# A change to a kernel

A Trainium2 kernel in raw Bass. Each change is traced through the code before it is run; then its result is given, and at the end why.

## The reference

~~~python
import numpy as np
import jax
import jax.numpy as jnp
def _softmax(x, axis=-1):
    return jax.nn.softmax(x, axis=axis)
def _gelu(x):
    return jax.nn.gelu(x, approximate=True)
def _silu(x):
    return jax.nn.silu(x)
def _sigmoid(x):
    return jax.nn.sigmoid(x)
def _layernorm(x, axis=-1, eps=1e-05):
    m = jnp.mean(x, axis=axis, keepdims=True)
    v = jnp.var(x, axis=axis, keepdims=True)
    return (x - m) / jnp.sqrt(v + eps)
def _scatter_add(tgt, idx, src, axis=0):
    return tgt.at[idx].add(src)
def _segment_sum(src, seg, n):
    return jax.ops.segment_sum(src, seg, n)
kernel_name = 'mk_macaron_d1_jaxref_r8_ac37a9'
def setup_inputs(seed: int=0):
    np.random.seed(seed)
    _w = jnp.asarray
    def _L0_attn_setup():
        import jax, jax.numpy as jnp
        import numpy as np
        D_MODEL = 128
        NUM_HEADS = 16
        D_K = D_MODEL // NUM_HEADS
        BATCH, SEQ = (2, 256)
        key = jax.random.key(seed)
        k = jax.random.split(key, 5)
        std = np.sqrt(2.0 / (D_MODEL + D_MODEL)).astype(np.float32)
        return {'x': jax.random.normal(k[0], (BATCH, SEQ, D_MODEL), dtype=jnp.float32), 'WQ': jax.random.normal(k[1], (D_MODEL, D_MODEL), dtype=jnp.float32) * std, 'WK': jax.random.normal(k[2], (D_MODEL, D_MODEL), dtype=jnp.float32) * std, 'WV': jax.random.normal(k[3], (D_MODEL, D_MODEL), dtype=jnp.float32) * std, 'WO': jax.random.normal(k[4], (D_MODEL, D_MODEL), dtype=jnp.float32) * std}
    _L0_attn_in = _L0_attn_setup()
    def _L0_ffn_setup():
        import jax, jax.numpy as jnp
        import numpy as np
        B, T, D, H, E, TOPK = (2, 256, 128, 256, 8, 2)
        key = jax.random.key(seed)
        ks = jax.random.split(key, 5)
        s_in = 1.0 / np.sqrt(D)
        s_hid = 1.0 / np.sqrt(H)
        return {'x': jax.random.normal(ks[0], (B, T, D), dtype=jnp.float32), 'gate_w': jax.random.normal(ks[1], (E, D), dtype=jnp.float32) * s_in, 'w1': jax.random.normal(ks[2], (E, H, D), dtype=jnp.float32) * s_in, 'w2': jax.random.normal(ks[3], (E, D, H), dtype=jnp.float32) * s_hid, 'w3': jax.random.normal(ks[4], (E, H, D), dtype=jnp.float32) * s_in}
    _L0_ffn_in = _L0_ffn_setup()
    _d = {'L0_attn_x': _L0_attn_in['x'], 'L0_attn_WQ': _L0_attn_in['WQ'], 'L0_attn_WK': _L0_attn_in['WK'], 'L0_attn_WV': _L0_attn_in['WV'], 'L0_attn_WO': _L0_attn_in['WO'], 'L0_ffn_gate_w': _L0_ffn_in['gate_w'], 'L0_ffn_w1': _L0_ffn_in['w1'], 'L0_ffn_w2': _L0_ffn_in['w2'], 'L0_ffn_w3': _L0_ffn_in['w3']}
    _x0 = _d['L0_attn_x']
    _d['L0_attn_x'] = jax.random.normal(jax.random.fold_in(jax.random.key(seed), 1), (16, 256, 128), dtype=_x0.dtype)
    del _x0
    return _d
def reference(L0_attn_x, L0_attn_WQ, L0_attn_WK, L0_attn_WV, L0_attn_WO, L0_ffn_gate_w, L0_ffn_w1, L0_ffn_w2, L0_ffn_w3):
    def _L0_attn_ref(x, WQ, WK, WV, WO):
        import jax, jax.numpy as jnp
        import numpy as np
        D_MODEL = 128
        NUM_HEADS = 16
        D_K = D_MODEL // NUM_HEADS
        BATCH, SEQ = (2, 256)
        B, S, E = x.shape
        mask = jnp.where(jnp.triu(jnp.ones((S, S), dtype=bool), k=1), -jnp.inf, 0.0).astype(x.dtype)
        def heads(W):
            return (x @ W).reshape(B, S, NUM_HEADS, D_K).transpose(0, 2, 1, 3)
        Q, K, V = (heads(WQ), heads(WK), heads(WV))
        score = jnp.einsum('bhqd,bhkd->bhqk', Q, K) / jnp.sqrt(jnp.asarray(D_K, x.dtype))
        score = score + mask
        score = score - jnp.max(score, axis=-1, keepdims=True)
        score = jnp.exp(score)
        score = score / jnp.sum(score, axis=-1, keepdims=True)
        out = jnp.einsum('bhqk,bhkd->bhqd', score, V)
        out = out.transpose(0, 2, 1, 3).reshape(B, S, E)
        return out @ WO
    def _L0_ffn_ref(x, gate_w, w1, w2, w3):
        import jax, jax.numpy as jnp
        import numpy as np
        B, T, D, H, E, TOPK = (2, 256, 128, 256, 8, 2)
        b, t, d = x.shape
        flat = x.reshape(-1, d)
        probs = jax.nn.softmax(flat @ gate_w.T, axis=-1)
        weights, idx = jax.lax.top_k(probs, TOPK)
        weights = weights / jnp.sum(weights, axis=-1, keepdims=True)
        combine = jnp.sum(jax.nn.one_hot(idx, E, dtype=flat.dtype) * weights[..., None], axis=1)
        h1 = jnp.einsum('nd,ehd->neh', flat, w1)
        h3 = jnp.einsum('nd,ehd->neh', flat, w3)
        y = jnp.einsum('neh,edh->ned', jax.nn.silu(h1) * h3, w2)
        out = jnp.einsum('ned,ne->nd', y, combine)
        return out.reshape(b, t, d)
    x = L0_attn_x
    x = x + 0.5 * _L0_ffn_ref(_layernorm(x, axis=-1), L0_ffn_gate_w, L0_ffn_w1, L0_ffn_w2, L0_ffn_w3)
    x = x + _L0_attn_ref(_layernorm(x, axis=-1), L0_attn_WQ, L0_attn_WK, L0_attn_WV, L0_attn_WO)
    x = x + 0.5 * _L0_ffn_ref(_layernorm(x, axis=-1), L0_ffn_gate_w, L0_ffn_w1, L0_ffn_w2, L0_ffn_w3)
    return x
_drawn_inputs = setup_inputs
def setup_inputs(seed=0):
    import zlib
    import numpy as np
    out = dict(_drawn_inputs(seed))
    spreads = {}
    factors = {}
    for name, (base, spread) in spreads.items():
        noise = np.random.default_rng([zlib.crc32(name.encode()), seed]).standard_normal(out[name].shape)
        drawn = base * np.exp(spread * noise) if base else spread * noise
        out[name] = jnp.asarray(drawn.astype(out[name].dtype))
    for name, factor in factors.items():
        out[name] = (out[name] * factor).astype(out[name].dtype)
    return out
~~~

## The kernel

This version passes the check below. Parts that the changes do not touch are left out, as marked.

~~~python
import struct
from contextlib import ExitStack
import numpy as np
import concourse.bass as bass
from concourse import mybir
F32 = mybir.dt.float32
F16 = mybir.dt.float16
BF16 = mybir.dt.bfloat16
I32 = mybir.dt.int32
ALU = mybir.AluOpType
ACT = mybir.ActivationFunctionType
AX = mybir.AxisListType
P = 128
D = 128
SEQ = 256
HEADS, DK = 16, 8
E, HID = 8, 256
TILES = 4
GTOK = TILES * P
CHUNKS = E * HID // P
LAG = 3
HG = 4
PAIRS = 8
HALF = 64
WSCALE = 256.0
EPS = 1e-5
NEG = -1.0e30
MLIMIT = 60000.0
SM_SCALE = DK ** -0.5
# ... lines 30 to 37 stand in the diff
NT = tuple((2 * n * P + E * (SLOTS - 1)) // SLOTS for n in RT)
NTMAX = max(NT)
RTMAX = max(RT)
ETILES = RTMAX * P // SLOTS
Y_TILE = tuple(sum(NT[:s]) for s in range(SETS))
U_TILE = Y_TILE
U_SECOND = U_TILE[SECOND]
U_DENSE = sum(NT)
U_END = U_DENSE + E * BLOCKS
A_TILE = tuple(sum(RT[:s]) for s in range(SETS))
D_H = 2
D_HID = 4
D_Y = 2
D_IO = 4
D_YG = 4
D_XT = 6
D_YW = 2
D_S = 1
D_ST = 1
D_PT = 4
D_O = 1
def freed(n):
    return n + 1
def done(n, depth=0):
    return n + 1 + depth
def build_macaron(nc, x_in, w_up1, w_up3, w_down, w_small, out, batches):
    groups = batches * SEQ // GTOK
    assert groups == GROUPS and batches == 2 * GROUPS
# ... lines 66 to 70 left out
    with ctx:
        def sb(name, shape, dt):
            return ctx.enter_context(nc.sbuf_tensor(name, shape, dt))
# ... lines 74 to 80 left out
        w2h = sb("w2h", [P, CHUNKS * D], F16)
        w2l = sb("w2l", [P, CHUNKS * D], F16)
        NSMALL = 4 * D + E
        wsh = sb("wsh", [P, NSMALL], F16)
        wsl = sb("wsl", [P, NSMALL], F16)
        wsmall_f = sb("wsmall_f", [P, NSMALL], F32)
        ident = sb("ident", [P, P], F32)
        ident_h = sb("ident_h", [P, P], F16)
        ident_b = sb("ident_b", [P, P], BF16)
        causal = sb("causal", [P, 4, P], BF16)
        causal_t = sb("causal_t", [P, 4, P], BF16)
        rank = sb("rank", [P, ALL, E], F32)
        earlier = sb("earlier", [P, P], BF16)
        ones_b = sb("ones_b", [P, P], BF16)
        zeros = sb("zeros", [P, 2 * D], F16)
        bounds = sb("bounds", [P, E, ETILES], F32)
        before = sb("before", [P, E, E], F32)
        tile_no = sb("tile_no", [P, NTMAX, E - 1], F32)
        stats = sb("stats", [P, TILES, 6], F32)
        meanvar = sb("meanvar", [P, TILES, 2], F32)
        var_eps = sb("var_eps", [P, TILES], F32)
        minus_half = sb("minus_half", [P, TILES], F32)
        rstd = sb("rstd", [P, TILES], F32)
# ... lines 104 to 114 stand in the diff
        xth = sb("xth", [P, 2, 2, GTOK], F16)
        logit = sb("logit", [P, ALL, E], F32)
        masked = sb("masked", [P, ALL, E], F32)
        score = sb("score", [P, ALL, E], F32)
        hot1 = sb("hot1", [P, ALL, E], F32)
        hot2 = sb("hot2", [P, ALL, E], F32)
        comb = sb("comb", [P, DT, E], F32)
        top = sb("top", [P, 6, ALL], F32)
        chosen = sb("chosen", [P, RTMAX + 1, E], BF16)
        over = sb("over", [P, E, ETILES], F32)
        ntiles = sb("ntiles", [P, E], F32)
        shares = sb("shares", [P, E, E], F32)
        start = sb("start", [P, E], F32)
        passed = sb("passed", [P, NTMAX, E - 1], F32)
        expert = sb("expert", [P, NTMAX], F32)
        woffset = sb("woffset", [P, SETS, NTMAX + 1], I32)
        place = sb("place", [P, RTMAX, E], F32)
        rowf = sb("rowf", [P, 2, RTMAX], F32)
        row = sb("row", [P, SETS, 2, RTMAX], I32)
        weight = sb("weight", [P, 2, 2, ALL], F32)
        yg = sb("yg", [P, D_YG, 2, D], F32)
        qksplit = sb("qksplit", [P, 2, 4, GTOK], F16)
        zc = sb("zc", [P, 2, 2, PAIRS, GTOK], F16)
# ... lines 138 to 162 left out
        silu = part_of(D_H, [2 * SLOTS], F32)
        prod = part_of(D_H, [2 * SLOTS], F32)
# ... lines 165 to 168 left out
        xt_first = part_of(D_XT, [2, SLOTS])
        xt_second = qksplit[:, :, :, :].rearrange("p a b c -> p (a b c)")[:, 0:D_XT * 2 * SLOTS]\
            .rearrange("p (n a b) -> p n a b", n=D_XT, a=2)
# ... lines 172 to 183 left out
        x_loaded = [sem(f"x_loaded{g}") for g in range(GROUPS)]
# ... lines 185 to 188 left out
        consts = sem("consts")
# ... lines 190 to 199 left out
        rg_ready = sem("rg_ready")
# ... lines 201 to 208 left out
        hi_done = sem("hi_done")
# ... lines 210 to 230 left out
        zeroed = [sem(f"zeroed{k}") for k in range(SETS)]
        scattered = [sem(f"scattered{k}") for k in range(SETS)]
        xt_loaded = [sem(f"xt_loaded{k}") for k in range(2 * D_XT)]
# ... lines 234 to 285 left out
        def x_place(s, i):
            k = Y_TILE[s] + i - (U_SECOND if s >= SECOND else 0)
            ring, first = (xt_second, D_XT) if s >= SECOND else (xt_first, 0)
            return ring[:, k % D_XT], xt_loaded[first + k % D_XT], k // D_XT
        def tile_before(s, i):
            k = Y_TILE[s] + i - D_XT
            return None if k < (U_SECOND if s >= SECOND else 0) else k
# ... lines 293 to 295 left out
        GATHERS = ([(0, t, k) for t in range(RT[0]) for k in range(2)],
                   [(s, t, k) for s in (3, 4) for t in range(RT[s]) for k in range(2)])
# ... lines 298 to 301 left out
        def add_units(b):
            tiles = [EARLY + 2 * b + v for v in (0, 1)]
            return [(1 if t < R0[2] else 2, t - R0[1 if t < R0[2] else 2]) for t in tiles]
        def b_ok(b):
            return not isinstance(b, int) or b < batches
        def G_ok(g):
            return not isinstance(g, int) or g < groups
        AHEAD = 4
        def score_bank(b, q, u):
            k = AHEAD + u
            seq, pos = (b + 1, q + 1) if k < PAIRS else (b + 2, q + 2)
            return None if isinstance(seq, int) and seq >= batches else (seq, pos, k % PAIRS)
        def score_banks(n):
            return B_S if n % 2 == 0 else B_ST
        def m1_use(b):
            return 5 * b - 1
        def max_use(b):
            return m1_use(b) + 2
        M1_TAIL = m1_use(batches)
        @block.sync
        def _(sp):
            xv = x_in.rearrange("(t p) d -> p t d", p=P)
            Xv = X[:, :].rearrange("p (t d) -> p t d", d=D)
            for g in range(groups):
                sp.dma_start(Xv[:, g * TILES:(g + 1) * TILES, :], xv[:, g * TILES:(g + 1) * TILES, :])\
                    .then_inc(x_loaded[g], 16)
                if g == 0:
                    sp.dma_start(wsmall_f[:, :], w_small).then_inc(small_loaded, 16)
# ... lines 330 to 342 stand in the diff
                    sp.wait_ge(h3_ready, done(tile_before(s, i)))
                sp.dma_start_transpose(x, sorted_x[s][i * SLOTS:(i + 1) * SLOTS, :]).then_inc(loaded, 16)
            def store(s, i):
                y, _ = y_place(s, i)
                sp.wait_ge(y_copied, done(Y_TILE[s] + i, D_Y))
                sp.dma_start(sorted_y[s][i * SLOTS:(i + 1) * SLOTS, :].rearrange("(u p) d -> p u d", p=P), yb[:, y])\
                    .then_inc(y_stored[y], 16)
            def keep_products(g, par):
                hold(sp, m0_freed, m0_use(g, 2) + 1)
                for half in range(2):
                    if not isinstance(g, int) or g > 1:
                        hold(sp, zc_done[half], 48 * (g - 1))
                sp.dma_start(qk_rows[par], qksplit[:, par]).then_inc(qk_stored, 16)
            def stack(g, par, half):
                hold(sp, qk_stored, 16 * (g + 1))
                if not isinstance(g, int) or g > 1:
                    hold(sp, st_ready, done(PAIRS * (2 * g - 3) + 4 * half + 3))
                src = qk_rows[par].rearrange("(h i) c t -> i c h t", i=2 * DK)
                pairs = slice(4 * half, 4 * half + 4)
                for r, parts in enumerate((slice(1, 3), slice(1, 4, 2), slice(0, 3, 2))):
                    for side in range(2):
                        part = (parts.start, (parts.start + (parts.step or 1)))[side]
                        sp.dma_start(zc[r:P:8, par, side, pairs, :], src[:, part, pairs, :])\
                            .then_inc(zc_done[half], 16)
            def place_max(b, q):
                hold(sp, m1_freed, (max_use(b - 1) + 1) if not isinstance(b, int) or b > 0 else 1)
                e = q % 2
                for a in range(2):
                    r = HALF * (a + 1) - 1
                    sp.dma_start(zc[r:r + 1, (q // 2) % 2, 0, :, e * SEQ:(e + 1) * SEQ],
                                 negmax_t[a:HEADS:2, q % 2, :]).then_inc(m_placed, 16)
            def step(b, q, G):
                fresh = q % 2 == 1 and G_ok(G + 2)
                if fresh:
                    keep_products(G + 2, (q // 2) % 2)
                if b_ok(b + 1):
                    place_max(b + 1, q + 1)
                if fresh:
                    for half in range(2):
                        stack(G + 2, (q // 2) % 2, half)
            def experts(tiles, beside=None, first_loads=lambda s, i: -D_XT):
                for k in range(-D_XT, len(tiles)):
                    for j, (s, i) in enumerate(tiles):
                        if max(j - D_XT, first_loads(s, i)) == k:
# ... lines 387 to 392 stand in the diff
                        beside(k)
                for tile in tiles[-LAG:]:
                    store(*tile)
            def first_groups(k):
                if k == U_SECOND - LAG - 1:
                    keep_products(0, 0)
                if k == U_SECOND - LAG:
                    sp.wait_ge(consts, CONSTS)
                    for half in range(2):
                        stack(0, 0, half)
            def second_set(s, i):
                return Y_TILE[s] - 2 + i // 3 if s > 0 else -D_XT
            experts([(s, i) for s in range(SECOND) for i in range(NT[s])], first_groups, second_set)
            keep_products(1, 1)
            place_max(0, 0)
            for half in range(2):
                stack(1, 1, half)
            for b in range(batches):
                step(b, b % 4, b // 2)
                if b in (2, 4):
                    fill(2 + b // 2)
            experts([(s, i) for s in (3, 4) for i in range(NT[s])])
            ov = out.rearrange("(t p) d -> p t d", p=P)
            def finished(t, n):
                sp.dma_start(ov[:, t:t + n, :], Xv[:, t:t + n, :]).then_inc(out_done, 16)
            def dense_finished(m):
                sp.wait_ge(y_added, done(E * m + E - 1, D_Y))
                finished(D0 + 2 * m, 2)
            def routed_finished(s, t, n):
                sp.wait_ge(x_sum, 2 * (A_TILE[s] + t + n))
                finished(R0[s] + t, n)
            for t in range(0, 12, TILES):
                routed_finished(3, t, TILES)
            dense_finished(0)
            routed_finished(3, 12, TILES)
            routed_finished(4, 0, TILES)
            dense_finished(1)
            routed_finished(4, 4, TILES)
            routed_finished(4, 8, 2)
            dense_finished(2)
            sp.wait_ge(out_done, 16 * 10)
        @block.gpsimd
        def _(pool):
            ps = nc.gpsimd
            ps.memset(zeros[:, :], 0.0).then_inc(consts, 1)
            ps.memset(minus_half[:, :], -0.5).then_inc(consts, 1)
            ps.memset(ident[:, :], 0.0).then_inc(consts, 1)
            pool.wait_ge(consts, 3)
            ps.affine_select(out=ident[:, :], in_=ident[:, :], compare_op=ALU.not_equal, fill=1.0, base=0,
                             pattern=[[-1, P]], channel_multiplier=1).then_inc(consts, 1)
            pool.wait_ge(consts, 4)
            ps.tensor_copy(ident_h[:, :], ident[:, :]).then_inc(consts, 1)
            ps.tensor_copy(ident_b[:, :], ident[:, :]).then_inc(consts, 1)
            def routing_constants():
                ps.iota(rank[:, :, :], pattern=[[0, ALL], [-1, E]], base=E, channel_multiplier=0,
                        allow_small_or_imprecise_dtypes=True).then_inc(consts, 1)
                ps.memset(ones_b[:, :], 1.0).then_inc(consts, 1)
                ps.memset(earlier[:, :], 1.0).then_inc(consts, 1)
                ps.memset(chosen[:, RTMAX, :], 0.0).then_inc(consts, 1)
                ps.memset(before[:, :, :], 1.0).then_inc(consts, 1)
                ps.iota(bounds[:, :, :], pattern=[[0, E], [SLOTS, ETILES]], base=0, channel_multiplier=0,
                        allow_small_or_imprecise_dtypes=True).then_inc(consts, 1)
                ps.iota(tile_no[:, :, :], pattern=[[1, NTMAX], [0, E - 1]], base=0, channel_multiplier=0,
                        allow_small_or_imprecise_dtypes=True).then_inc(consts, 1)
                pool.wait_ge(consts, 13)
                ps.affine_select(out=earlier[:, :], in_=earlier[:, :], compare_op=ALU.is_ge, fill=0.0,
                                 base=-1, pattern=[[1, P]], channel_multiplier=-1).then_inc(consts, 1)
                ps.affine_select(out=before[:, :, :], in_=before[:, :, :], compare_op=ALU.is_ge, fill=0.0,
                                 base=-1, pattern=[[1, E], [-1, E]], channel_multiplier=0).then_inc(consts, 1)
            def masks():
                ps.memset(causal[:, :, :], 0.0).then_inc(consts, 1)
                ps.memset(causal_t[:, :, :], 0.0).then_inc(consts, 1)
                pool.wait_ge(consts, 21)
                ps.affine_select(out=causal[:, :, :], in_=causal[:, :, :], compare_op=ALU.is_ge, fill=NEG,
                                 base=0, pattern=[[0, 4], [-1, P]], channel_multiplier=1).then_inc(consts, 1)
                ps.affine_select(out=causal_t[:, :, :], in_=causal_t[:, :, :], compare_op=ALU.is_ge, fill=NEG,
                                 base=0, pattern=[[0, 4], [1, P]], channel_multiplier=-1).then_inc(consts, 1)
            ONES = struct.unpack("<f", struct.pack("<HH", 0x3C00, 0x3C00))[0]
            def key_columns():
                pool.wait_ge(w_lo, 13)
                for par in range(2):
                    for side, value in ((0, 0.0), (1, ONES)):
                        ps.memset(zc[:, par, side].rearrange("p a b -> p (a b)").bitcast(F32), value)\
                            .then_inc(consts, 1)
            def value_columns():
                ps.memset(vaug[:, :], 0.0).then_inc(vaug_set, 1)
                pool.wait_ge(vaug_set, 1)
                ps.memset(vaug[:, :, :, :, DK:DK + 1], 1.0).then_inc(vaug_set, 1)
            def layer_norm(n):
                hold(pool, ln_mean, TILES * (n + 1))
                ps.tensor_scalar(var_eps[:, :], meanvar[:, :, 1], EPS, None, ALU.add).then_inc(eps_added, 1)
                pool.wait_ge(eps_added, done(n))
                ps.tensor_tensor(rstd[:, :], var_eps[:, :], minus_half[:, :], ALU.pow).then_inc(rstd_done, 1)
            def route_norm(s, g, buf):
                n = GROUPS * s + g
                hold(pool, r_mean, TILES * (n + 1))
                ps.tensor_scalar(r_var_eps[:, buf, :], r_meanvar[:, buf, :, 1], EPS, None, ALU.add)\
                    .then_inc(r_eps_added, 1)
                if s == 0:
                    ps.tensor_scalar(r_shift[:, buf, :], r_meanvar[:, buf, :, 0], -1.0, None, ALU.mult)\
                        .then_inc(r_shift_made, 1)
                pool.wait_ge(r_eps_added, done(n))
                ps.tensor_tensor(r_rstd[:, buf, :], r_var_eps[:, buf, :], minus_half[:, :], ALU.pow)\
                    .then_inc(r_rstd_done, 1)
                if s == 0:
                    pool.wait_ge(r_rstd_done, done(n))
                    pool.wait_ge(r_shift_made, n + 1)
                    ps.tensor_tensor(r_shift[:, buf, :], r_shift[:, buf, :], r_rstd[:, buf, :], ALU.mult)\
# ... lines 501 to 506 stand in the diff
                    pool.wait_ge(xs_lo, GROUPS * (s // SECOND) + -(-(R0[s] + RT[s]) // TILES))
                    pool.wait_ge(zeroed[s], 16)
                for k in ks:
                    if pace is not None:
                        pace(2 * t + k)
                    ps.indirect_dma_start(
                        out=sorted_x[s],
                        out_offset=bass.IndirectOffsetOnAxis(ap=row[:, s, k, t:t + 1], axis=0),
                        in_=xs[:, R0[s] + t, :], in_offset=None).then_inc(scattered[s], 16)
            def gather(s, t, ks=range(2)):
                if t == 0 and 0 in ks:
                    for y in range(D_IO):
                        pool.wait_ge(y_stored[y], 16 + 16 * stores(s, y))
                a = A_TILE[s] + t
                if a >= D_YG:
                    pool.wait_ge(x_sum, 2 * (a - D_YG + 1))
                for k in ks:
                    ps.indirect_dma_start(
                        out=yg[:, a % D_YG, k, :], out_offset=None, in_=sorted_y[s],
                        in_offset=bass.IndirectOffsetOnAxis(ap=row[:, s, k, t:t + 1], axis=0))\
# ... lines 527 to 536 stand in the diff
            key_columns()
            layer_norm(0)
            value_columns()
            layer_norm(1)
            masks()
            for t in range(EARLY - R0[1]):
                gather(1, t)
            def clamp(b, q):
                hold(pool, m_combined, done(b))
                ps.tensor_scalar(negmax_h[:, q % 2],
                                 negmax[:, q % 2].rearrange("p h a s -> p s (h a)")[:, 0:2, :],
                                 -MLIMIT, MLIMIT, ALU.max, ALU.min).then_inc(clamp_done, 1)
            def step(b, q, G, scores=True, ln=True, gathers=(), route=None, scatters=(None, ())):
                first, moments = scatters
                for slot in range(PAIRS):
                    if slot == 3 and scores:
                        clamp(b + 1, q + 1)
                    if slot == 2 and q % 2 == 0 and ln:
                        layer_norm(G + 2)
                    if gathers and slot in (0, 1, 4, 5):
                        batch_pace(b, slot)
                        gather(*gathers[slot // 4], [slot % 2])
                    if slot == 1 and route is not None:
                        route_norm(1, *route)
                    for n, u in enumerate(moments):
                        if u == slot:
                            batch_pace(b, u)
                            scatter(3, (first + n) // 2, ks=[(first + n) % 2])
# ... lines 565 to 573 left out
            route_norm(1, GROUPS - 1, GROUPS % 2)
            assert sent == 2 * RT[3]
            for d in range(2 * RT[4]):
                pool.wait_ge(hi_done, done(U_TILE[3] + LAG + 6 * d // 10, D_H))
                scatter(4, d // 2, ks=[d % 2])
            for d, (s, t, k) in enumerate(GATHERS[1]):
                pool.wait_ge(y_ready, done(gather_unit(1, d), D_HID))
                gather(s, t, [k])
        @block.scalar
        def _(act):
            s_ = nc.scalar
            act.sem_inc(silu_done, D_H)
            act.sem_inc(hi_done, D_H)
            act.sem_inc(y_copied, D_Y)
            for q in range(D_IO):
                act.sem_inc(y_stored[q], 16)
            act.sem_inc(exp_done, D_ST)
            act.sem_inc(o_copied, D_O)
            act.wait_ge(small_loaded, 16)
            s_.activation(wsh[:, :], wsmall_f[:, :], ACT.Copy, scale=WSCALE).then_inc(w_hi, 1)
            def x_high(use, par):
                act.wait_ge(m0_ready, done(use))
                s_.activation(xh[:, par, :], bank[:, B_M0, :], ACT.Copy).then_inc(m0_hi, 1)
            def normalise_first(g):
                act.wait_ge(r_scaled, g + 1)
                if g >= 2:
# ... lines 600 to 606 stand in the diff
                    act.wait_ge(r_xn_first, TILES * (g + 1))
                else:
                    act.wait_ge(r_xn_done, TILES * (g + 1))
                s_.activation(xs[:, bass.ds(TILES * g, TILES), 0:D], r_xn[:, g % 2], ACT.Copy)\
                    .then_inc(xs_hi, 1)
            def transposed_first(g):
                act.wait_ge(rt_ready, g + 1)
                if g >= 2:
                    act.wait_ge(rg_ready, g - 1)
                s_.activation(xth[:, g % 2].rearrange("p a b -> p (a b)"), rt_bank(g), ACT.Copy)\
                    .then_inc(rt_copied, 1)
            def transposed(g):
                act.wait_ge(m0_ready, done(m0_route(g)))
                s_.activation(xth[:, 0].rearrange("p a b -> p (a b)"), bank[:, B_M0, :].bitcast(F16),
                              ACT.Copy).then_inc(m0_freed, 1)
            def tanh(n, t0, count):
                act.wait_ge(gate_diff, n + 1)
                s_.activation(top[:, 5, t0:t0 + count], top[:, 4, t0:t0 + count], ACT.Tanh, scale=0.5 / WSCALE)\
                    .then_inc(gate_tanh, 1)
            def block_copy(m):
                act.wait_ge(t_ready, done(m))
                if m >= 2:
                    act.wait_ge(h3_ready, done(block_end(m - 2)))
                s_.activation(xd[:, m % 2].rearrange("p a b -> p (a b)"), t_bank, ACT.Copy)\
                    .then_inc(t_copied, 1)
            def hidden(n):
                act.wait_ge(h1_ready, done(n))
                act.wait_ge(prod_done, freed(n))
                s_.activation(silu[:, n % D_H], bank[:, B_H1 + n % 2, :], ACT.Silu, scale=1.0 / WSCALE)\
                    .then_inc(silu_done, 1)
            def hidden_high(n):
                act.wait_ge(prod_done, done(n, D_H))
                act.wait_ge(y_ready, freed(n))
                s_.activation(hidh[:, n % D_HID], prod[:, n % D_H], ACT.Copy).then_inc(hi_done, 1)
# ... lines 641 to 652 left out
            def y_weigh(m, e):
# ... lines 654 to 657 left out
                for u in range(2):
                    s_.activation(yw[:, n % D_YW, u * D:(u + 1) * D], y_half(U_DENSE + n)[:, u * D:(u + 1) * D],
                                  ACT.Copy, scale=comb[:, 2 * m + u, e:e + 1]).then_inc(y_weighted, 1)
# ... lines 661 to 675 left out
            def weight_high(k):
                for n, w in enumerate((w1h, w3h, w2h)):
                    act.wait_ge(w_loaded[3 * k + n], 16)
                    s_.activation(w[:, k * 512:(k + 1) * 512], wstage[:, 3 * k + n, :], ACT.Copy,
                                  scale=WSCALE).then_inc(w_hi, 1)
            for g in range(GROUPS):
# ... lines 682 to 687 left out
            transposed_first(GROUPS - 1)
            weight_high(2)
            weight_high(3)
            for s in range(SECOND):
                tanh(s, R0[s], RT[s])
            for i in range(LAG):
                ahead(i, 0, U_SECOND)
            def q_high(G, par):
                act.wait_ge(m0_ready, done(m0_use(G, 1)))
                s_.activation(qksplit[:, par, 1, :], bank[:, B_M0, :], ACT.Copy, scale=1.0 / WSCALE)\
                    .then_inc(m0_hi, 1)
            def k_high(G, par):
                act.wait_ge(m0_ready, done(m0_use(G, 2)))
                s_.activation(qksplit[:, par, 2, :], bank[:, B_M0, :], ACT.Copy, scale=1.0 / WSCALE)\
                    .then_inc(m0_hi, 1)
            def v_copy(G, par):
                act.wait_ge(m0_ready, done(m0_use(G, 3)))
                s_.activation(vaug[:, par, :, :, 0:DK],
                             bank[:, B_M0, :].rearrange("p (t h d) -> p t h d", t=TILES, d=DK),
                             ACT.Copy, scale=1.0 / WSCALE).then_inc(m0_freed, 1)
# ... lines 708 to 720 left out
            def step(b, q, G, prev=True, route=None):
                for u in range(PAIRS):
# ... lines 723 to 726 left out
                    s_.activation(pt[:, hg, (u % 2) * 768:(u % 2 + 1) * 768].rearrange("p (a n) -> p a n", a=2),
                                  bank[:, B_ST:B_ST + 2, 0:384], ACT.Exp, scale=SM_SCALE).then_inc(exp_done, 1)
# ... lines 729 to 737 left out
                    if b == ROUTED and u == 7:
                        tanh(3, R0[3], RT[3])
# ... lines 740 to 780 left out
            def last_group(slot):
                if slot == 3:
                    tanh(4, R0[4], RT[4])
                if slot == 4:
                    rows_high(1, GROUPS - 1)
                if slot == 7:
                    transposed(GROUPS - 1)
# ... lines 788 to 798 left out
        def _(dve):
            v_ = nc.vector
            dve.sem_inc(prod_done, D_H)
            dve.sem_inc(lo_done, D_H)
# ... lines 803 to 825 left out
            def row_stats(g, buf, tiles):
                for t in tiles:
                    v_.bn_stats(r_stats[:, buf, t, :], x_tile(TILES * g + t)).then_inc(r_stated, 1)
            def row_means(s, g, buf):
                for t in range(TILES):
                    hold(dve, r_stated, TILES * (GROUPS * s + g) + t + 1)
                    v_.bn_aggr(r_meanvar[:, buf, t, :], r_stats[:, buf, t, :]).then_inc(r_mean, 1)
            def normalise_rows(g, buf, tiles=range(TILES)):
                dve.wait_ge(r_rstd_done, done(GROUPS + g))
                dve.wait_ge(xs_lo, GROUPS + g)
                for t in tiles:
                    v_.tensor_scalar(r_xn[:, g % 2, t, :], x_tile(TILES * g + t),
                                     r_meanvar[:, buf, t, 0:1], r_rstd[:, buf, t:t + 1], ALU.subtract, ALU.mult)\
                        .then_inc(r_xn_done, 1)
            def rows_low(s, g):
                dve.wait_ge(xs_hi, GROUPS * s + g + 1)
# ... lines 842 to 844 left out
            def logits_first(g):
                dve.wait_ge(rg_ready, g + 1)
# ... lines 847 to 853 left out
            def statistics(s, g, buf):
                row_stats(g, buf, range(TILES))
                row_means(s, g, buf)
# ... lines 857 to 872 left out
            def second(t0, n, s=None):
# ... lines 874 to 877 left out
                if s is not None:
                    routed = slice(R0[s], R0[s] + RT[s])
                    v_.tensor_tensor(chosen[:, RTMAX - RT[s]:RTMAX, :], hot1[:, routed, :], hot2[:, routed, :],
# ... lines 881 to 883 left out
            def places(s):
                n = RT[s]
# ... lines 886 to 897 left out
            def rows_of_tokens(s):
                n = RT[s]
                dve.wait_ge(m0_freed, M0_SUMS[s] + 1)
                for k, hot in enumerate((hot1, hot2)):
                    link(v_.tensor_tensor(score[:, 0:n, :], hot[:, R0[s]:R0[s] + n, :], place[:, 0:n, :], ALU.mult))
# ... lines 903 to 925 left out
            def low_part(n):
                q = n % D_HID
                dve.wait_ge(hi_done, done(n, D_H))
                dve.wait_ge(y_ready, freed(n))
                v_.tensor_tensor(hidl[:, q], prod[:, n % D_H], hidh[:, q], ALU.subtract)\
                    .then_inc(lo_done, 1)
            def product(n):
                dve.wait_ge(h3_ready, done(n))
                dve.wait_ge(silu_done, done(n, D_H))
                dve.wait_ge(hi_done, freed(n))
                dve.wait_ge(lo_done, freed(n))
                v_.scalar_tensor_tensor(prod[:, n % D_H], bank[:, B_H3 + n % 2, :], 1.0 / WSCALE,
                                        silu[:, n % D_H], ALU.mult, ALU.mult).then_inc(prod_done, 1)
            def add(s, t):
                a = A_TILE[s] + t
                buf, tile = a % D_YG, R0[s] + t
                dve.wait_ge(gathered[buf], 32 * (a // D_YG + 1))
                for k in range(2):
                    v_.scalar_tensor_tensor(x_tile(tile), yg[:, buf, k, :],
                                            weight[:, s // SECOND, k, tile:tile + 1],
# ... lines 946 to 951 left out
                    dve.wait_ge(y_added, done(n - 1, D_Y))
                tiles = x_tile(D0 + 2 * m, 2)
                v_.tensor_tensor(tiles, yw[:, n % D_YW, :], tiles, ALU.add).then_inc(y_added, 1)
            def units(n0, n1, beside=None):
                for n in range(n0, n1):
                    product(n)
                    low_part(n - 1)
                    if beside:
                        beside(n - LAG)
            def dense(beside):
                for m in range(BLOCKS):
                    for e in range(E):
                        n = U_DENSE + E * m + e
                        if n + LAG < U_END:
                            product(n + LAG)
                        if n + LAG - 1 < U_END:
                            low_part(n + LAG - 1)
                        weighted_add(m, e)
                        beside(n)
            def weight_low(k):
                cols = slice(k * 512, (k + 1) * 512)
                for n, (hi, lo) in enumerate(((w1h, w1l), (w3h, w3l), (w2h, w2l))):
# ... lines 974 to 987 stand in the diff
                    dve.wait_ge(rg_copied, 2)
                    dve.wait_ge(consts, 15)
                    highest(0, RT[0])
                    second(0, RT[0], 0)
                if g == 6:
                    dve.wait_ge(rg_copied, 5)
# ... lines 994 to 999 stand in the diff
                if g == 5:
                    tile_experts(0)
                if g == 6:
                    places(1)
                    rows_of_tokens(1)
            weight_low(0)
            logits_first(GROUPS - 2)
            weight_low(1)
            logits_first(GROUPS - 1)
            tile_experts(1)
            weight_low(2)
            weight_low(3)
            dve.wait_ge(rg_copied, GROUPS)
            highest(R0[2], RT[2])
            second(R0[2], RT[2], 2)
            weights(0, 0, R0[0], RT[0])
            weights(1, 0, R0[1], RT[1])
            places(2)
            rows_of_tokens(2)
            tile_experts(2)
            weights(2, 0, R0[2], RT[2])
            product(0)
# ... lines 1022 to 1058 left out
            def step(b, q, G, prev=True, adds=(), route=None, buf=None):
                odd = q % 2 == 1
                for k in range(PAIRS):
# ... lines 1062 to 1092 left out
                    if b == ROUTED:
                        if k == 2:
                            dve.wait_ge(m0_freed, m0_route(3) + 2)
                            highest(R0[3], RT[3])
                        if k == 5:
                            second(R0[3], RT[3], 3)
                    if b == ROUTED + 1:
# ... lines 1100 to 1105 left out
                        if k == 7:
                            weights(3, 1, R0[3], RT[3])
# ... lines 1108 to 1171 left out
            dve.wait_ge(m0_freed, m0_route(GROUPS - 2) + 2)
            highest(R0[4], RT[4])
            o_norm(batches, M1_TAIL, 0)
            second(R0[4], RT[4], 4)
# ... lines 1176 to 1184 left out
            statistics(1, GROUPS - 1, GROUPS % 2)
            def last_group(unit):
# ... lines 1187 to 1190 left out
                if slot == 4:
                    normalise_rows(GROUPS - 1, GROUPS % 2)
                if slot == 5:
                    tile_experts(4)
                    weights(4, 1, R0[4], RT[4])
                if slot == 6:
                    rows_low(1, GROUPS - 1)
                if slot == 9:
                    logits(GROUPS - 1)
                if slot == 10:
                    dve.wait_ge(m0_freed, m0_route(GROUPS - 1) + 2)
# ... lines 1202 to 1212 left out
        def _(pe):
# ... lines 1214 to 1250 left out
            def gate_first(g):
# ... lines 1252 to 1254 left out
                gates(rg_bank(g), g % 2).then_inc(rg_ready, 1)
            def transpose_rows(g, halves=range(2)):
                if 0 in halves:
                    pe.wait_ge(xs_hi, GROUPS + g + 1)
                    pe.wait_ge(m0_freed, m0_route(g))
                if 1 in halves:
                    pe.wait_ge(xs_lo, GROUPS + g + 1)
# ... lines 1262 to 1267 left out
            def sums(s):
                n = RT[s]
# ... lines 1270 to 1293 left out
            def weight_columns(s, count=None):
# ... lines 1295 to 1298 left out
                base = Y_TILE[s] - (U_SECOND if s >= SECOND else 0)
# ... lines 1300 to 1330 left out
            def down(n, offset):
# ... lines 1332 to 1334 left out
                pe.wait_ge(hi_done, done(n, D_H))
# ... lines 1336 to 1342 left out
                pe.wait_ge(lo_done, done(n, D_H))
# ... lines 1344 to 1349 left out
            def tile_down(s, i):
                if s == SECOND and i == 1:
# ... lines 1352 to 1383 left out
            pe.wait_ge(consts, 6)
            pe.wait_ge(w_lo, 1)
            transpose_first(0)
            for g in range(1, GROUPS):
                if g == 3:
                    pe.wait_ge(consts, 15)
# ... lines 1390 to 1394 left out
            gate_first(GROUPS - 1)
# ... lines 1396 to 1398 left out
            pe.wait_ge(rg_copied, GROUPS)
# ... lines 1400 to 1581 left out
            def last_group(slot):
                if slot == 3:
                    sums(4)
                if slot == 7:
                    transpose_rows(GROUPS - 1)
                if slot == 9:
                    gate(GROUPS - 1)
# ... lines 1589 to 1613 left out
~~~

## The check

Each version is built for the chip and then run in the instruction-level simulator with its race detector on. The run must end, and the outputs must be finite and agree with the reference within bounds. A version can fail by a data race, a semaphore race, a deadlock, NaN or inf, wrong values, a read of memory that it has not written, or a refusal by the build. The simulator fills memory that was never written with NaN and refuses most reads of bytes that still belong to an earlier tile.

## Change 1, to the kernel above

~~~diff
--- before.py
+++ after.py
@@ -30,8 +30,8 @@
 SLOTS = 256
 GROUPS = 8
 ALL = GROUPS * TILES
-R0 = (0, 8, 19, 0, 16)
-RT = (8, 11, 13, 16, 10)
+R0 = (0, 8, 18, 0, 16)
+RT = (8, 10, 14, 16, 10)
 SETS, SECOND = 5, 3
 D0, DT = 26, 6
 BLOCKS = DT // 2
@@ -104,11 +104,11 @@
         xn = sb("xn", [P, TILES, D], F32)
         xh = sb("xh", [P, 2, GTOK], F16)
         xl = sb("xl", [P, 2, GTOK], F16)
-        r_stats = sb("r_stats", [P, 4, TILES, 6], F32)
-        r_meanvar = sb("r_meanvar", [P, 4, TILES, 2], F32)
-        r_var_eps = sb("r_var_eps", [P, 4, TILES], F32)
-        r_rstd = sb("r_rstd", [P, 4, TILES], F32)
-        r_shift = sb("r_shift", [P, 4, TILES], F32)
+        r_stats = sb("r_stats", [P, GROUPS, TILES, 6], F32)
+        r_meanvar = sb("r_meanvar", [P, GROUPS, TILES, 2], F32)
+        r_var_eps = sb("r_var_eps", [P, GROUPS, TILES], F32)
+        r_rstd = sb("r_rstd", [P, GROUPS, TILES], F32)
+        r_shift = sb("r_shift", [P, GROUPS, TILES], F32)
         r_xn = sb("r_xn", [P, 2, TILES, D], F32)
         warm = sb("warm", [P, 2], F32)
         xs = sb("xs", [P, ALL, 2 * D], F16)
@@ -330,13 +330,13 @@
             def fill(k):
                 sp.dma_start(sorted_x[k].rearrange("(t p) d -> p t d", p=P),
                              zeros[:, :].unsqueeze(1).broadcast_to([P, rows[k] // P, 2 * D])).then_inc(zeroed[k], 16)
+            sp.wait_ge(consts, 1)
+            fill(0)
             for m in range(4):
                 for n, w in enumerate((w_up1, w_up3, w_down)):
                     sp.dma_start(wstage[:, 3 * m + n, :], w[:, m * 512:(m + 1) * 512])\
                         .then_inc(w_loaded[3 * m + n], 16)
-            sp.wait_ge(consts, 1)
-            for k in range(SECOND):
-                fill(k)
+            fill(1)
             def load(s, i):
                 x, loaded, _ = x_place(s, i)
                 if tile_before(s, i) is not None:
@@ -387,6 +387,8 @@
                             if i == 0:
                                 sp.wait_ge(scattered[s], 16 * 2 * RT[s])
                             load(s, i)
+                            if s == 0 and i == D_XT - 1:
+                                fill(2)
                     if k >= LAG:
                         store(*tiles[k - LAG])
                     if beside:
@@ -501,6 +503,12 @@
                         .then_inc(r_scaled, 1)
             def batch_pace(b, u):
                 pool.wait_ge(st_ready, done(PAIRS * b + u))
+            def head_pace(n):
+                if 4 <= n <= 12 and n % 2 == 0:
+                    pool.wait_ge(rg_ready, 2 + n // 2)
+            def unit_pace(n):
+                if n >= 4 and n % 2 == 0:
+                    pool.wait_ge(hi_done, done((n - 4) * 2 // 3, D_H))
             def scatter(s, t, pace=None, ks=range(2)):
                 if t == 0 and 0 in ks:
                     pool.wait_ge(rows_done, s + 1)
@@ -527,10 +535,13 @@
                         .then_inc(gathered[a % D_YG], 16)
             routing_constants()
             for g in range(GROUPS):
-                route_norm(0, g, g % 4)
-            for s in range(SECOND):
-                for t in range(RT[s]):
-                    scatter(s, t)
+                route_norm(0, g, g)
+            for t in range(RT[0]):
+                scatter(0, t, head_pace)
+            for t in range(RT[1]):
+                scatter(1, t, unit_pace)
+            for t in range(RT[2]):
+                scatter(2, t, lambda n: unit_pace(2 * RT[1] + n))
             for d, (s, t, k) in enumerate(GATHERS[0]):
                 pool.wait_ge(y_ready, done(gather_unit(0, d), D_HID))
                 gather(s, t, [k])
@@ -600,7 +611,7 @@
                     act.wait_ge(xs_lo, g - 1)
                 for t in range(TILES):
                     s_.activation(r_xn[:, g % 2, t, :], X[:, (TILES * g + t) * D:(TILES * g + t + 1) * D], ACT.Identity,
-                                  bias=r_shift[:, g % 4, t:t + 1], scale=r_rstd[:, g % 4, t:t + 1])\
+                                  bias=r_shift[:, g, t:t + 1], scale=r_rstd[:, g, t:t + 1])\
                         .then_inc(r_xn_first, 1)
             def rows_high(s, g):
                 if s == 0:
@@ -974,14 +985,12 @@
                     dve.wait_ge(w_hi, 2 + 3 * k + n)
                     v_.scalar_tensor_tensor(lo[:, cols], wstage[:, 3 * k + n, :], WSCALE, hi[:, cols],
                                             ALU.mult, ALU.subtract).then_inc(w_lo, 1)
-            dve.wait_ge(x_loaded[0], 16)
-            statistics(0, 0, 0)
-            dve.wait_ge(x_loaded[1], 16)
-            statistics(0, 1, 1)
+            def statistics_first(g):
+                dve.wait_ge(x_loaded[g], 16)
+                statistics(0, g, g)
+            for g in range(4):
+                statistics_first(g)
             for g in range(GROUPS):
-                if g + 2 < GROUPS:
-                    dve.wait_ge(x_loaded[g + 2], 16)
-                    statistics(0, g + 2, (g + 2) % 4)
                 if g >= 2:
                     logits_first(g - 2)
                 if g == 3:
@@ -994,6 +1003,11 @@
                     highest(R0[1], RT[1])
                     second(R0[1], RT[1], 1)
                 rows_low(0, g)
+                if g < 2:
+                    statistics_first(4 + g)
+                if g == 2:
+                    statistics_first(6)
+                    statistics_first(7)
                 if g == 3:
                     places(0)
                     rows_of_tokens(0)
~~~

### Trace

1. The hunks in order.
 - `R0`/`RT`: set 1 goes from tiles 8..18 to 8..17, and set 2 from 19..31 to 18..31. `NT`, `Y_TILE` and `A_TILE` follow.
 - `r_stats`, `r_meanvar`, `r_var_eps`, `r_rstd`, `r_shift`: four buffers become eight.
 - SP: `fill(0)` moves before the weight loads, `fill(1)` goes after them, and `fill(2)` goes after the load of tile (0, 5).
 - Pool: new `head_pace` on `rg_ready` and `unit_pace` on `hi_done`; `route_norm(0, g, g)`; paced scatters.
 - ACT: `r_shift` and `r_rstd` are indexed by `g`.
 - DVE: statistics 0..3 come first, 4 and 5 after `rows_low` 0 and 1, and 6 and 7 after `rows_low` 2.

2. Sizes. `NT[s] = (256n + 2040) // 256 = n + 7`, so NT goes from (15, 18, 20, 23, 17) to (15, 17, 21, 23, 17). The first three still sum to 53, so `U_SECOND` = 53 and `U_DENSE` = 93 stay. `Y_TILE` = (0, 15, 32, 53, 76). `A_TILE` = (0, 8, 18, 32, 48), which equals `R0` for the first three sets. `RTMAX` 16 and `NTMAX` 23 stay, so `chosen`, `place` and `tile_no` keep their shapes. In `chosen[:, RTMAX - RT[s]:RTMAX]`, set 2 uses columns 2..15, which is 14 tiles and matches `routed`.

3. Do set 1's logits exist when read? Tiles 8..17 end in group 4. At `g == 6`, DVE has issued `logits_first(4)` and waits `rg_copied` 5. The scatter wait `-(-(R0[s] + RT[s]) // TILES)` gives ceil(18/4) = 5 for set 1 and 8 for set 2. Tile 18, now in set 2, is handled after `rg_copied` 8. Each count covers its range.

4. Eight buffers. The writers are `statistics(0, g, g)` and `route_norm(0, g, g)`; the ACT reader uses index `g`. All three names agree for g = 0..7. `minus_half` stays `[P, TILES]` against `r_var_eps[:, buf, :]`, also TILES wide. The growth is 4·(24+8+4+4+4)·4 = 704 bytes per partition; the full total cannot be formed from the printed lines. The later pass prints buffer 0 (`GROUPS % 2`), with holds on `r_stated` and `r_mean` counted from 32 upward. Buffer 0's first-pass readers ended with group 0, earlier than before, so reuse has more distance.

5. Can the DVE reorder starve ACT or Pool? Before `rows_low(g)` the old code had issued statistics through g+2. Now, before `rows_low(0)`, they reach 3; before 1, they reach 4; before 2, 5; before 3, 7. Every point has at least the old coverage. Group order 0..7 is kept, so `TILES * (GROUPS * s + g) + t + 1` still counts correctly. The `x_loaded[g]` waits survive inside `statistics_first`, and SP issues all x loads with no wait ahead of them.

6. SP fills. `sp.wait_ge(consts, 1)` still precedes `fill(0)`, and Pool's first instruction is the memset of `zeros`. The weight loads then wait on that one memset, which depends on nothing. `fill(1)` follows on SP. In `experts`, tile i of set 0 loads at k = i - 6, so `fill(2)` is issued at k = -1, before any store. It is met once: the condition is `s == 0 and i == D_XT - 1`. Scatters into set 2 wait `zeroed[2]` 16. This is a plain DMA beside transposes, and the Trainium skill's DMA page says a transpose next to ordinary DMAs needs nothing.

7. `head_pace`. For set 0, n = 2t+k runs 0..15; at n = 4, 6, 8, 10, 12 it waits `rg_ready` 4, 5, 6, 7, 8. `gate_first` increments once per group, 8 in all, so the last wait is reachable. Can PE's gate 7 depend on a scatter? Its visible inputs come from ACT's copies and DVE's row parts, fed by `route_norm`, all issued on Pool before the scatters. SP's first block on `scattered[0]` comes after the weight loads and `fill(1)`. No cycle appears.

8. `unit_pace` for set 1: n = 4..18 even waits for hi of unit (n-4)·2//3, so 0, 1, 2, 4, 5, 6, 8, 9. SP first needs `scattered[1]` = 320 when tile 15 loads, at k = max(9, `Y_TILE[1] - 2` = 13) = 13. By then loads through tile 14 were issued at k = 8, and stores through unit 9 at k = 12. hi(9) needs a `hidl`/`hidh` slot freed by `down(5)` and tile 9, already loaded. DVE reaches `product(0)` after `rows_of_tokens(2)` and `tile_experts(2)`, neither of which visibly waits for a scatter. The set closes.

9. `unit_pace` for set 2: the argument is 20+n, n = 0..27, even values 20..46. It waits for unit 10 first, 19 at argument 34 ((30·2)//3 = 20, so in fact unit 20), and 28 at 46. SP blocks on `scattered[2]` = 448 when tile 32 loads at k = max(26, 30) = 30. Before that it issued tile 31 at k = 25 and stores through 26 at k = 29. hi(28) needs tile 28, `y_ready` of unit 24, and the y ring of four slots. With LAG 3, units up to 25 need stores up to about 21. SP has passed those, so hi(28) does not need the blocked SP.

10. The pace has another consequence. Set 0's gathers follow all scatters on Pool, so none is issued until hi(28). DVE's `add(0, t)` waits `gathered[buf]`. If DVE placed an add ahead of `product(28)`, DVE would wait for Pool and Pool for hi(28), a cycle. `gather_unit` and the `beside` function placing these adds are left out. The printed lines bound it only from below: the first gather needs all `y_stored` of set 0, whose store 14 is issued at k = 17. Set 0's adds to tiles 0 to 3 must end before `layer_norm(0)`, whose product is kept at k = 49. A start from 29 onward fits; a start near 18 to 25 would hang. This stays open.

11. Batch gathers. `add_units` selects the set by `t < R0[2]`, so tile 18 becomes (2, 0) and tile 17 (1, 9), both in range. `gather` at t = 0 waits `y_stored` for that set, and the `x_sum` ring index `A_TILE[s] + t` remains continuous across 17 and 18. `EARLY` is left out, but it is used only through these formulas in the printed lines.

12. Weighing. Sizes, buffers, statistics order, fills and both pace functions close on printed lines, with margins of several units. The riskiest new dependency is the set 2 scatter on hi(28) against SP's wait at k = 30, closed because tile 28 is loaded and stores through 26 are issued before it. The residue is a deadlock through set 0's gathers if its adds come before unit 28. Nothing printed shows such a placement, so a pass is the forecast, with a hang as the main alternative.

Verdict before the run: it passes the check (chance of passing: 69 in 100).

### Result

The version passed the check.

## Why change 1 passed

A near version produced NaN or inf:

~~~text
NonfiniteError: sorted_x0 has 1536 nan elements, 2.34375%
~~~

From that version to this one (the hunks that bear on the fault; 6 others are left out):

~~~diff
--- before.py
+++ after.py
@@ -332,8 +332,10 @@
                              zeros[:, :].unsqueeze(1).broadcast_to([P, rows[k] // P, 2 * D])).then_inc(zeroed[k], 16)
             sp.wait_ge(consts, 1)
+            fill(0)
             for m in range(4):
                 for n, w in enumerate((w_up1, w_up3, w_down)):
                     sp.dma_start(wstage[:, 3 * m + n, :], w[:, m * 512:(m + 1) * 512])\
                         .then_inc(w_loaded[3 * m + n], 16)
+            fill(1)
             def load(s, i):
                 x, loaded, _ = x_place(s, i)
@@ -386,4 +388,6 @@
                                 sp.wait_ge(scattered[s], 16 * 2 * RT[s])
                             load(s, i)
+                            if s == 0 and i == D_XT - 1:
+                                fill(2)
                     if k >= LAG:
                         store(*tiles[k - LAG])
@@ -409,5 +413,5 @@
                 step(b, b % 4, b // 2)
                 if b in (2, 4):
-                    pass
+                    fill(2 + b // 2)
             experts([(s, i) for s in (3, 4) for i in range(NT[s])])
             ov = out.rearrange("(t p) d -> p t d", p=P)
@@ -500,9 +504,15 @@
             def batch_pace(b, u):
                 pool.wait_ge(st_ready, done(PAIRS * b + u))
+            def head_pace(n):
+                if 4 <= n <= 12 and n % 2 == 0:
+                    pool.wait_ge(rg_ready, 2 + n // 2)
+            def unit_pace(n):
+                if n >= 4 and n % 2 == 0:
+                    pool.wait_ge(hi_done, done((n - 4) * 2 // 3, D_H))
             def scatter(s, t, pace=None, ks=range(2)):
                 if t == 0 and 0 in ks:
                     pool.wait_ge(rows_done, s + 1)
                     pool.wait_ge(xs_lo, GROUPS * (s // SECOND) + -(-(R0[s] + RT[s]) // TILES))
-                    pass
+                    pool.wait_ge(zeroed[s], 16)
                 for k in ks:
                     if pace is not None:
~~~

The sorted copies are only partly filled by tokens. Set 0 scatters 8 · 128 · 2 = 2048 rows, while `NT[0]` = 15 tiles of `SLOTS` = 256 hold 3840. `load` then transposes whole tiles, padding rows included. Those rows hold defined bytes only because `fill(0)` writes zeros into `sorted_x[0]` after `sp.wait_ge(consts, 1)`. Set 0's scattered token rows land after the zeros, and not under them, only because of `pool.wait_ge(zeroed[s], 16)`. Change 1 moves `fill(0)` ahead of the weight loads, leaves `fill(1)` behind them and moves `fill(2)` after the load of tile (0, 5). All keep that wait on Pool.

The near version has no `fill(0)`, `fill(1)` or `fill(2)`, and `pass` in place of the `zeroed` wait and of `fill(2 + b // 2)`. Its message names `sorted_x0` with 1536 NaN elements, 2.34375%. A row has 2 · D = 256 elements, so that is 6 rows, and the percentage is taken over 65536 elements, which is one 256-row tile. Likely this is the first tile load, with six padding rows that no token reached. The deciding rule, NaN in memory never written, is the checker's. That garbage padding would stay out of token results on a chip, since gathers use `row`, is not run.

The trace in hindsight. Step 6 decided the point that the near version breaks, but only as an ordering check: fills kept, `zeroed[2]` waited for. It never said that padding rows of a loaded tile depend on the zeros, and step 12 ranked a hang as riskiest instead. Step 9 says "19 at argument 34"; (34 - 4) · 2 // 3 = 20, which the same step corrects. The other recounts hold: `NT` = (15, 17, 21, 23, 17), 704 bytes, `scattered` at 320 and 448, units 0 to 28. Step 10 rested on left-out lines, the placement of set 0's adds, and left a hang open; the run settles that in the simulator. Step 11 did not see `EARLY`, and its formulas are not the only printed use: `for t in range(EARLY - R0[1])` on Pool is another. Step 7 argued from PE's visible inputs only.

To carry over. When the zero fills of a partly scattered buffer are moved, count scattered rows against the rows that whole-tile loads read. Then check that each buffer still has its fill, and that its first scatter waits for that fill's full semaphore count.
